# Two transformer layers with softmax attention, Laplace attention and routed experts

A Trainium2 kernel in raw Bass, and a series of changes to it. Each change is traced through the code, then its result is given.

Each of the four compute engines runs a `Fori` loop over the rounds, and inside it walks the same step list `LAYER0` for the first layer, then a fixed sequence for the second. TensorE fills five PSUM buffers: `misc`, `pair`, the accumulator `acc`, and the two-slot rings `ring1` and `ring2`; ScalarE and VectorE read them out, and Pool forms masks, sums and expert inputs in SBUF. Apart from `acc`, each fill has an index, its place in `MISC`, `PAIR`, `RING1` or `RING2` or, for the second layer's ring units, an offset behind them such as `R_FFN`, and the semaphores named full and free count fills and releases up to that index. SBUF buffers such as `kmask`, `qrep`, `negmax` and `xe` rotate over two or three slots, and a slot is rewritten after a wait that covers its last reader. The sync queue loads inputs and weights and stores `out_tm`, ordered by semaphores.

## The inputs

The reference program's inputs, by name, type and shape:

~~~text
L0_attn_x: float32 [8, 512, 128]
L0_attn_ln_gamma: float32 [128]
L0_attn_ln_beta: float32 [128]
L0_attn_w_qkv: float32 [128, 384]
L0_attn_b_qkv: float32 [384]
L0_attn_w_out: float32 [128, 128]
L0_attn_b_out: float32 [128]
L0_ffn_wq: float32 [128, 128]
L0_ffn_wk: float32 [128, 128]
L0_ffn_wv: float32 [128, 128]
L0_ffn_wp: float32 [128, 128]
L0_ffn_wo: float32 [128, 128]
L0_ffn_ln1_g: float32 [128]
L0_ffn_ln1_b: float32 [128]
L0_ffn_ln2_g: float32 [128]
L0_ffn_ln2_b: float32 [128]
L0_ffn_sel_w: float32 [128, 32]
L0_ffn_keys: float32 [32, 128, 128]
L0_ffn_values: float32 [32, 128, 128]
L1_attn_Wqk: float32 [128, 128]
L1_attn_bqk: float32 [128]
L1_attn_gamma: float32 [2, 128]
L1_attn_beta: float32 [2, 128]
L1_attn_Wv: float32 [128, 128]
L1_attn_bv: float32 [128]
L1_attn_rel_emb: float32 [32, 1]
L1_ffn_ln_w: float32 [128]
L1_ffn_ln_b: float32 [128]
L1_ffn_router_w: float32 [128, 8]
L1_ffn_gate_w: float32 [8, 128, 256]
L1_ffn_up_w: float32 [8, 128, 256]
L1_ffn_down_w: float32 [8, 256, 128]
L1_ffn_sh_gate: float32 [128, 256]
L1_ffn_sh_up: float32 [128, 256]
L1_ffn_sh_down: float32 [256, 128]
~~~

## The kernel

This version passes the check below. Parts that the changes do not touch are left out, as marked.

~~~python
from contextlib import ExitStack
import numpy as np
import concourse.bass as bass
from concourse import mybir
ALU = mybir.AluOpType
ACT = mybir.ActivationFunctionType
AX = mybir.AxisListType
F32 = mybir.dt.float32
F32R = mybir.dt.float32r
U32 = mybir.dt.uint32
P = 128
TT = 4
T = P * TT
HD = 8
HG = 4
NG = 4
E0, TOPK = 32, 4
E1 = 8
EPS = 1e-5
STEPS = 44
MAX_BUCKETS, MAX_DISTANCE = 32, 128
ERF_P = 0.3275911
ERF_A = (0.254829592, -0.284496736, 1.421413741, -1.453152027, 1.061405429)
def group_steps(cur):
    steps = []
    for n in range(16):
        def at(*slots):
            return n in slots
        if at(15) and cur + 1 < 2 * NG:
            steps.append(("shift", cur + 1, 0))
        if cur >= 0:
            steps.append(("prob", cur, n))
        if cur >= 1 and at(1):
            steps.append(("pv", cur - 1, 3))
        if cur >= 1 and at(2):
            steps.append(("acc", cur - 1, 0))
        if cur + 2 == NG and at(0):
            steps.append(("proj", 1, 0))
        if cur + 2 < 2 * NG and at(2 if cur >= 0 else 12):
            steps.append(("rep", cur + 2, 0))
        if 0 <= cur + 1 < NG:
            if at(0, 3, 6, 9):
                steps.append(("rot", cur + 1, n // 3))
            if at(2, 5, 8, 11):
                steps.append(("rot_split", cur + 1, n // 3))
            steps += [("max", cur + 1, m) for m in range(16) if 3 + m * 12 // 16 == n]
        elif NG <= cur + 1 < 2 * NG:
            steps += [("max", cur + 1, m) for m in range(16) if m * 14 // 16 == n]
        if cur >= 0 and at(5, 9, 13):
            steps.append(("pv", cur, (n - 5) // 4))
        if cur >= 1 and at(5):
            steps.append(("heads", cur - 1, 0))
        if cur == NG:
            steps += [(what, 0, 0) for what, slot in (("onT", 7), ("out", 9), ("ln2_stats", 10), ("ln2_scale", 12))
                      if at(slot)]
        if cur == NG + 1:
            steps += [(what, 0, k) for what, slot, k in
                      [("x2T", 0, 0), ("sel", 2, 0), ("gT", 14, 0)] +
                      [("top4", (3, 5, 6, 7, 8, 9, 10, 11)[k], k) for k in range(8)] if at(slot)]
        if cur >= NG + 2 and n % 2:
            steps += experts(8 * (cur - NG - 2) + n // 2)
    return steps
def experts(e):
    return [("expert", 0, e)] + ([("val", 0, e - 1)] if e else [])
def end_steps():
    steps = [("pv", 2 * NG - 1, 3)]
    last = {17: [("acc", 2 * NG - 1, 0)], 19: [("heads", 2 * NG - 1, 0)], 22: [("onT", 1, 0)], 24: [("out", 1, 0)]}
    for e in range(16, E0):
        steps += experts(e) + last.get(e, [])
    return steps + [("val", 0, E0 - 1)]
LAYER0 = ([("rep", 0, 0)] + [s for cur in range(-1, 2 * NG) for s in group_steps(cur)] + end_steps())
MISC = []
PAIR = []
RING1, RING2 = [], []
for _what, _g, _n in LAYER0:
    if _what == "proj":
        MISC += [f"v{_g}"]
    if _what in ("shift", "heads", "onT", "out"):
        MISC += [f"{_what}{_g}"]
    if _what in ("x2T", "sel", "gT"):
        MISC += [_what]
    if _what in ("proj", "rep"):
        PAIR.append(f"{_what}{_g}")
    if _what == "rot":
        PAIR.append(f"rot{_g}_{_n}")
    if _what == "max":
        RING1.append(f"max{_g * 16 + _n}")
    if _what == "prob":
        RING2.append(f"prob{_g * 16 + _n}")
    if _what == "expert":
        RING1.append(f"key{_n}")
        RING2.append(f"gate{_n}")
MISC += ["moe", "xn1T", "xfT", "router", "v1l", "wT", "zT", "v0", "fin"]
PAIR += ["moe"] + [f"w{e}" for e in range(E1)] + ["proj0"]
R_SIM = len(RING1)
R_FFN = R_SIM + TT
N1 = R_FFN + 2 * (E1 + 1)
R2_QK = len(RING2)
R2_FFN = R2_QK + 1
N2 = R2_FFN + 2 * (E1 + 1)
def build(nc, io, out):
    rounds = io["x"].shape[0]
    ctx = ExitStack()
    with ctx:
        base = (nc.sbuf_base + 63) // 64 * 64
        cursor = [base]
        def at(name, shape, dt, where):
            return nc.alloc_sbuf_tensor_at(name, shape, dt, offset=where)
        def size(shape):
            return int(np.prod(shape[1:])) * 4
        def sb(name, shape, dt=F32):
            t = at(name, shape, dt, cursor[0])
            cursor[0] += (size(shape) + 31) // 32 * 32
            return t
        def region(nbytes, *layouts):
            start = cursor[0]
            got = []
            for layout in layouts:
                here = start
                for name, shape, dt in layout:
                    got.append(at(name, shape, dt, here))
                    here += (size(shape) + 31) // 32 * 32
                assert here - start <= nbytes, (here - start, nbytes)
            cursor[0] += nbytes
            return got
# ... lines 126 to 199 left out
        def bank(name, shape):
            return ctx.enter_context(nc.psum_tensor(name, shape, F32))
# ... lines 202 to 206 left out
        def sem(name):
            return ctx.enter_context(nc.semaphore(name))
# ... lines 209 to 255 left out
        GROUPS = 2 * NG
        ROTS = NG * HG
        LNS = 5
        LAP_STEPS = 2
        FFN_LOADS = 7 * 16
        NM, NP = len(MISC), len(PAIR)
        NA = GROUPS + 1
        N_LOADS = 39
        (C_BQ, C_BK, C_GA, C_BA, C_G1, C_B1, C_G2, C_B2, C_BQK, C_GM0, C_GM1, C_BE0, C_BE1,
         C_LW, C_LB, C_Z) = range(16)
        def col(c):
            return cols[:, c:c + 1]
        def tiles(ap):
            return ap.rearrange("p (t c) -> p t c", t=TT)
        qkT = on_tm[:, :, :].rearrange("p t c -> p (t c)")
        LAP = [0, 4 * P, 7 * P, 9 * P, 10 * P]
        LAP_STD = (0.25 * np.pi) ** 0.5 * 2 ** 0.5
        LAP_MU = 0.5 ** 0.5
        START_MISC, START_PAIR = ["zT", "v0"], ["proj0"]
        def misc_before(it, name):
            return START_MISC.index(name) if it is None else it * NM + len(START_MISC) + MISC.index(name)
        def norms_before(it, n):
            return n if it is None else it * LNS + (n if n >= 2 else n + LNS)
        def pair_before(it, name):
            return START_PAIR.index(name) if it is None else it * NP + len(START_PAIR) + PAIR.index(name)
        START_PROJ = 2 * E1
        START = {1: 2, 3: 3, START_PROJ: 4}
        ERF = (2, 4, 5, 6, 7, 8, 9, 10, 11, 12, 12, 13, 14, 15)
        block = ctx.enter_context(nc.Block())
        @block.sync
        def _(sp):
# ... lines 287 to 316 left out
            def one_round(it, following):
# ... lines 318 to 322 left out
                sp.dma_start(gate_w[:, E1, :], io["sh_gate"]).then_inc(ffn_loaded, 16)
                sp.dma_start(up_w[:, 0:E1, :], io["up_w"].rearrange("e d i -> d e i")).then_inc(ffn_loaded, 16)
                sp.dma_start(up_w[:, E1, :], io["sh_up"]).then_inc(ffn_loaded, 16)
                for a in range(2):
                    sp.dma_start(down_w[:, 0:E1, a, :], io["down_w"][:, a * P:(a + 1) * P, :]
                                 .rearrange("e i h -> i e h")).then_inc(ffn_loaded, 16)
                sp.dma_start(down_w[:, E1, :, :],
                             io["sh_down"].rearrange("(a i) h -> i a h", a=2)).then_inc(ffn_loaded, 16)
                sp.wait_ge(misc_free, misc_before(it, "fin") + 1)
                sp.dma_start(out[it].rearrange("(t p) c -> p t c", p=P), out_tm[:, :, :]).then_inc(out_stored, 16)
# ... lines 333 to 337 left out
        def _(pool):
# ... lines 339 to 347 left out
            def power(it, n):
                pool.wait_ge(var_ready, norms_before(it, n) + 1)
                pool.tensor_tensor(rstd[:, :], var[:, :], neghalf[:, :], ALU.pow).then_inc(rstd_ready, 1)
            power(None, 0)
            power(None, 1)
            with pool.Fori(0, rounds) as it:
                pool.wait_ge(round_done, it * 4 + 4)
                for what, g, n in LAYER0:
# ... lines 356 to 359 left out
                    elif what == "rep":
                        pool.wait_ge(pair_free, pair_before(it, f"rep{g}") + 1)
                        if g >= 3:
                            pool.wait_ge(ring2_full, it * N2 + RING2.index(f"prob{(g - 2) * 16 - 1}") + 1)
                        pool.tensor_tensor(pool_spare[:, :], neghalf[:, 0:1], neghalf[:, 0:1], ALU.add)
                        for h in range(HG):
# ... lines 366 to 368 left out
                    elif what == "rot":
                        pool.wait_ge(pair_free, pair_before(it, f"rot{g}_{n}") + 1)
                        pool.tensor_tensor(rot_a[:, k % 2, :], rot_a[:, k % 2, :], rot_b[:, k % 2, :],
                                           ALU.add).then_inc(usum_ready, 1)
# ... lines 373 to 378 left out
                def expert_input(e):
                    pool.wait_ge(pair_free, pair_before(it, f"w{e}") + 1)
                    x_e = xe[:, (e + 1) % 2, :]
                    pool.tensor_tensor(x_e, xfT[:, :], x_e, ALU.mult).then_inc(xe_ready, 1)
                def settle():
                    pool.tensor_tensor(pool_spare[:, :], neghalf[:, 0:1], neghalf[:, 0:1], ALU.add)
                def lap(n):
                    if n == 0:
                        pool.wait_ge(labs_ready, it + 1)
                        settle()
                        pool.tensor_scalar(lt[:, :], la[:, :], ERF_P, 1.0, ALU.mult, ALU.add).then_inc(lap_step, 1)
                        return
                    pool.wait_ge(lap_step, it * LAP_STEPS + n)
                    if n == 1:
                        pool.wait_ge(lrec_ready, it + 1)
                    settle()
                    pool.tensor_scalar(la[:, :], lt[:, :], ERF_A[4], 1.0, ALU.mult, ALU.mult).then_inc(lap_step, 1)
# ... lines 396 to 406 left out
        def _(act):
# ... lines 408 to 414 left out
            def project(it, a):
                act.wait_ge(pair_full, pair_before(it, f"proj{a}") + 1)
                act.activation(q_hi[:, :], pair[:, 0, :], ACT.Identity, bias=col(C_BQ if a else C_Z))
                act.activation(k_hi[:, :], pair[:, 1, :], ACT.Identity, bias=col(C_BK if a else C_Z))\
                    .then_inc(hi_ready, 1)
            act.wait_ge(round_done, 4)
            project(None, 0)
            with act.Fori(0, rounds) as it:
                act.wait_ge(round_done, it * 4 + 4)
                def misc_filled(name):
                    return misc_before(it, name) + 1
                for what, g, n in LAYER0:
# ... lines 427 to 429 left out
                    elif what == "rep":
                        act.wait_ge(pair_full, pair_before(it, f"rep{g}") + 1)
                        if g >= 1:
                            act.wait_ge(mask_ready, it * GROUPS + g)
                        act.activation(qrep[0:96, g % 3, :], pair[0:96, 0, :], ACT.Copy)
                        act.activation(krep[0:96, :], pair[0:96, 1, :], ACT.Copy).then_inc(pair_free, 1)
                    elif what == "prob":
                        i = g * 16 + n
                        r = RING2.index(f"prob{i}")
                        act.wait_ge(ring2_full, it * N2 + r + 1)
                        if i >= 8:
                            act.wait_ge(pv_done, it * (4 * GROUPS) + i // 4 - 1)
                        act.activation(probs[:, i % 8, :], ring2[:, r % 2, :], ACT.Exp,
                                       scale=float(HD) ** -0.5).then_inc(ring2_free, 1)
                    elif what == "rot_split":
                        k = g * HG + n
                        act.wait_ge(usum_ready, it * ROTS + k + 1)
                        act.activation(u_hi[:, HG * b + n, :], rot_a[:, k % 2, :], ACT.Copy).then_inc(uhi_ready, 1)
                    elif what == "shift":
                        act.wait_ge(misc_full, misc_filled(f"shift{g}"))
                        act.activation(qrep[96:P, g % 3, :], misc[0:32, :], ACT.Copy).then_inc(misc_free, 1)
                    elif what == "acc":
                        act.wait_ge(pv_done, it * (4 * GROUPS) + 4 * (g + 1))
                        if g >= 1:
                            act.wait_ge(misc_full, misc_filled(f"heads{g - 1}"))
                        act.activation(o_sb[:, :], acc[:, :], ACT.Copy).then_inc(acc_free, 1)
                    elif what == "onT":
                        act.wait_ge(misc_full, misc_filled(f"onT{g}"))
                        if g == 0:
                            act.wait_ge(out_stored, it * 16 + 16)
                        act.activation(tiles(out_tm[:, :, :].rearrange("p t c -> p (t c)")), tiles(misc[:, :]),
                                       ACT.Copy).then_inc(misc_free, 1)
                    elif what == "x2T":
                        act.wait_ge(misc_free, misc_filled("x2T"))
                        act.activation(x2_hi[:, :], x2T[:, :], ACT.Copy).then_inc(x2hi_ready, 1)
                    elif what == "sel":
                        act.wait_ge(misc_full, misc_filled("sel"))
                        act.activation(sg0[:, :, :].rearrange("p t e -> p (t e)"), misc[:, 0:TT * E0], ACT.Exp,
                                       scale=-1.0).then_inc(misc_free, 1)
                    elif what == "gT":
                        act.wait_ge(misc_full, misc_filled("gT"))
                        act.activation(gT[:, :], misc[0:64, :], ACT.Copy).then_inc(misc_free, 1)
                    elif what == "expert":
                        r = RING2.index(f"gate{n}")
                        act.wait_ge(ring2_full, it * N2 + r + 1)
                        if n >= 2:
                            act.wait_ge(ring1_free, it * N1 + RING1.index(f"key{n - 2}") + 1)
                        act.activation(gate_bc[:, n % 2, :], ring2[:, r % 2, :], ACT.Copy).then_inc(ring2_free, 1)
                act.wait_ge(pair_full, pair_before(it, "moe") + 1)
                act.activation(o_sb[:, :], pair[:, 1, :], ACT.Copy).then_inc(pair_free, 1)
                act.wait_ge(misc_full, misc_filled("xn1T"))
                act.activation(xn1T[:, :], misc[:, :], ACT.Copy).then_inc(misc_free, 1)
                act.wait_ge(ring2_full, it * N2 + R2_QK + 1)
                act.activation(qkT, ring2[:, R2_QK % 2, :], ACT.Silu, bias=col(C_BQK)).then_inc(ring2_free, 1)
                def gate_unit(i):
                    act.wait_ge(ring2_full, it * N2 + R2_FFN + i + 1)
                    if i >= 2:
                        act.wait_ge(ring1_free, it * N1 + R_FFN + i - 1)
                    act.activation(sg[:, i % 2, :], ring2[:, (R2_FFN + i) % 2, :], ACT.Silu).then_inc(ring2_free, 1)
                act.wait_ge(top1_ready, it + 1)
                act.activation(sc1[:, :], m81[:, :, 0], ACT.Sigmoid).then_inc(top1exp_ready, 1)
                gate_unit(0)
                gate_unit(1)
                act.wait_ge(misc_free, misc_filled("v1l"))
                act.activation(v1[:, :, :], v1[:, :, :], ACT.Silu).then_inc(v1_ready, 1)
                act.wait_ge(misc_full, misc_filled("wT"))
                act.activation(wT[:, :], misc[0:16, :], ACT.Copy).then_inc(misc_free, 1)
                def weights_bc(e):
                    act.wait_ge(pair_full, pair_before(it, f"w{e}") + 1)
                    if e >= 2:
                        act.wait_ge(ring1_full, it * N1 + R_FFN + 2 * (e - 1) + 2)
                    act.activation(xe[:, (e + 1) % 2, :], pair[:, 0, :], ACT.Copy).then_inc(pair_free, 1)
                weights_bc(0)
                act.wait_ge(ring1_free, it * N1 + R_FFN)
                act.activation(la[:, :], lz[:, :], ACT.Abs).then_inc(labs_ready, 1)
                act.activation(lp[:, :], lz[:, :], ACT.Square).then_inc(lsq_ready, 1)
                for i in range(2, 2 * (E1 + 1)):
                    if i % 2 == 0 and i // 2 < E1:
                        weights_bc(i // 2)
                    gate_unit(i)
                    if i == 5:
                        act.wait_ge(lsq_ready, it + 1)
                        act.activation(lp[:, :], lp[:, :], ACT.Exp, scale=-1.0).then_inc(lexp_ready, 1)
                    if i == START_PROJ:
                        project(it, 0)
                act.wait_ge(down_done, it * (2 * (E1 + 1)) + 2 * (E1 + 1))
                act.activation(o_sb[:, :], acc[:, :], ACT.Copy).then_inc(acc_free, 1)
                act.drain().then_inc(round_done, 1)
        @block.tensor
        def _(pe):
            pe.wait_ge(w_loaded, N_LOADS * 16)
            pe.transpose(misc[:, 0:P], pm_f[:, :], ident[:, :]).then_inc(pe_prep, 1)
            pe.wait_ge(dve_prep, 2)
            for g in range(NG):
                pe.matmul(pair[:, 0, g * P:(g + 1) * P], strip[:, g, 4:8, :], q_hi[:, 0:P], start=True, stop=False)
                ins = pe.matmul(pair[:, 0, g * P:(g + 1) * P], strip[:, g, 5:9, :], q_lo[:, 0:P],
                                start=False, stop=True)
            ins.then_inc(pe_prep, 1)
            pe.drain().then_inc(round_done, 1)
            def misc_turn(it, name):
                if it is not None or START_MISC.index(name):
                    pe.wait_ge(misc_free, misc_before(it, name))
            def transposed(it, src_tm, name):
                misc_turn(it, name)
                for t in range(TT):
                    ins = pe.transpose(misc[:, t * P:(t + 1) * P], src_tm[:, t * P:(t + 1) * P], ident[:, :])
                ins.then_inc(misc_full, 1)
            def flat(ap):
                return ap[:, :, :].rearrange("p t c -> p (t c)")
            def token_major(it, name, lhs, rhs, width):
                misc_turn(it, name)
                for t in range(TT):
                    ins = pe.matmul(misc[:, t * width:(t + 1) * width], lhs[:, t * P:(t + 1) * P], rhs,
                                    start=True, stop=True)
                ins.then_inc(misc_full, 1)
            def project(it, a):
                hT = hT0 if a else hT1
                if it is not None:
                    pe.wait_ge(pair_free, pair_before(it, f"proj{a}"))
                pe.matmul(pair[:, 0, :], w_att[:, 1 - a, 0:P], hT[:, :], start=True, stop=True)
                pe.matmul(pair[:, 1, :], w_att[:, 1 - a, P:2 * P], hT[:, :], start=True, stop=True)\
                    .then_inc(pair_full, 1)
                token_major(it, f"v{a}", hT, w_att[:, 1 - a, 2 * P:3 * P], P)
            def start(it):
                pe.wait_ge(z_ready, 1 if it is None else it * 4 + 5)
                transposed(it, flat(z_tm), "zT")
            def start_project(it):
                pe.wait_ge(misc_free, misc_before(it, "zT") + 1)
                project(it, 0)
# ... lines 559 to 561 left out
            with pe.Fori(0, rounds) as it:
                pe.wait_ge(round_done, it * 4 + 4)
                def pair_turn(name):
                    pe.wait_ge(pair_free, pair_before(it, name))
                for what, g, n in LAYER0:
                    b = g % 2
# ... lines 568 to 585 left out
                    elif what == "max":
                        h, t = n // TT, n % TT
                        r = RING1.index(f"max{g * 16 + n}")
                        if n == 0:
                            pe.wait_ge(pair_free, pair_before(it, f"rep{g}") + 1)
                            pe.wait_ge(mask_ready, it * GROUPS + g + 1)
                        if rel and t == 0:
                            pe.wait_ge(uhi_ready, it * ROTS + g * HG + h + 1)
                        if r >= 2:
                            pe.wait_ge(ring1_free, it * N1 + r - 1)
                        ins = pe.matmul(ring1[:, r % 2, :], q[0:96, t * P:(t + 1) * P],
                                        kmask[0:96, HG * (g % 3) + h, :], start=True, stop=not rel)
                        if rel:
                            ins = pe.matmul(ring1[:, r % 2, :], u_hi[:, HG * b + h, t * P:(t + 1) * P],
                                            pos_hi[:, :], start=False, stop=True)
                        ins.then_inc(ring1_full, 1)
                    elif what == "shift":
                        pe.wait_ge(ring1_free, it * N1 + RING1.index(f"max{g * 16 + 15}") + 1)
                        misc_turn(it, f"shift{g}")
                        for t in range(TT):
                            ins = pe.transpose(misc[0:32, t * P:(t + 1) * P], negmax[:, b, t, :], ident[:, :])
                        ins.then_inc(misc_full, 1)
                    elif what == "prob":
                        t, h = n // HG, n % HG
                        r = RING2.index(f"prob{g * 16 + n}")
                        if n == 0:
                            pe.wait_ge(misc_free, misc_before(it, f"shift{g}") + 1)
                            if rel:
                                pe.wait_ge(ulo_ready, it * ROTS + (g + 1) * HG)
                        if r >= 2:
                            pe.wait_ge(ring2_free, it * N2 + r - 1)
                        keys = slice(t * P, (t + 1) * P)
                        ins = pe.matmul(ring2[:, r % 2, :], kmask[:, HG * (g % 3) + h, keys], q,
                                        start=True, stop=not rel)
                        if rel:
# ... lines 621 to 624 left out
                            ins = pe.matmul(ring2[:, r % 2, :], pos_hi[:, keys], u_lo[:, HG * b + h, :],
                                            start=False, stop=True)
                        ins.then_inc(ring2_full, 1)
                    elif what == "pv":
                        pe.wait_ge(ring2_free, it * N2 + RING2.index(f"prob{g * 16 + HG * n + HG - 1}") + 1)
                        if n == 0:
                            pe.wait_ge(misc_free, misc_before(it, "v1") + 1 if g >= NG else it * NM + len(START_MISC))
                            if g >= 1:
                                pe.wait_ge(acc_free, it * NA + g)
# ... lines 634 to 656 left out
                    elif what == "expert":
                        if n == 0:
                            pe.wait_ge(x2lo_ready, it + 1)
                            pe.wait_ge(misc_free, misc_before(it, "gT") + 1)
                        r = RING2.index(f"gate{n}")
                        pe.wait_ge(ring2_free, it * N2 + r - 1)
                        pe.matmul(ring2[:, r % 2, :], pick[:, n:n + 1].to_broadcast([64, P]), gT[:, :],
                                  start=True, stop=True).then_inc(ring2_full, 1)
                        r = RING1.index(f"key{n}")
                        pe.wait_ge(ring1_free, it * N1 + r - 1)
                        pe.matmul(ring1[:, r % 2, :], keys_hi[:, n, :], x2_hi[:, :], start=True, stop=False)
                        pe.matmul(ring1[:, r % 2, :], keys_hi[:, n, :], x2_lo[:, :], start=False, stop=False)
                        pe.matmul(ring1[:, r % 2, :], keys_lo[:, n, :], x2_hi[:, :], start=False, stop=True)\
                            .then_inc(ring1_full, 1)
                    elif what == "val":
                        pe.wait_ge(ring1_free, it * N1 + RING1.index(f"key{n}") + 1)
                        if n == 0:
                            pair_turn("moe")
                        pe.matmul(pair[:, 1, :], vals[:, n, :], hmoe[:, n % 2, :], start=n == 0, stop=n == E0 - 1)\
                            .then_inc(val_done if n < E0 - 1 else pair_full, 1)
                pe.wait_ge(pair_free, pair_before(it, "moe") + 1)
                transposed(it, o_sb, "moe")
                pe.wait_ge(z_ready, it * 4 + 3)
                transposed(it, flat(xn), "xn1T")
                pe.wait_ge(z_ready, it * 4 + 4)
                transposed(it, flat(z1), "xfT")
                token_major(it, "router", xfT, w_rt[:, :], E1)
                pe.wait_ge(ring2_free, it * N2 + R2_QK - 1)
                pe.matmul(ring2[:, R2_QK % 2, :], w_l1[:, 0, :], xn1T[:, :], start=True, stop=True)\
                    .then_inc(ring2_full, 1)
                token_major(it, "v1l", xn1T, w_l1[:, 1, :], P)
                def gate_up(e, gates, ups):
                    w = e - 1 if e else E1
                    if e and gates:
                        pe.wait_ge(xe_ready, it * E1 + e)
                    src_e = xe[:, e % 2, :] if e else xfT[:, :]
                    for a in range(2):
                        i = 2 * e + a
                        half = slice(a * P, (a + 1) * P)
                        if gates:
                            pe.wait_ge(ring2_free, it * N2 + R2_FFN + i - 1)
                            pe.matmul(ring2[:, (R2_FFN + i) % 2, :], gate_w[:, w, half], src_e,
                                      start=True, stop=True).then_inc(ring2_full, 1)
                        if ups:
                            pe.wait_ge(ring1_free, it * N1 + R_FFN + i - 1)
                            pe.matmul(ring1[:, (R_FFN + i) % 2, :], up_w[:, w, half], src_e,
                                      start=True, stop=True).then_inc(ring1_full, 1)
                pe.wait_ge(ffn_loaded, it * FFN_LOADS + FFN_LOADS)
                gate_up(0, True, False)
                pe.wait_ge(q1_ready, it + 1)
                for jt in range(TT):
                    i = R_SIM + jt
                    pe.wait_ge(ring1_free, it * N1 + i - 1)
                    pe.matmul(ring1[:, i % 2, 0:T - jt * P], k1T[:, jt * P:(jt + 1) * P], q1T[:, jt * P:T],
                              start=True, stop=True).then_inc(ring1_full, 1)
                gate_up(0, False, True)
                pe.wait_ge(w_ready, it + 1)
                misc_turn(it, "wT")
                for t in range(TT):
                    ins = pe.transpose(misc[0:16, t * P:(t + 1) * P], whl[:, t, :], ident[:, :])
                ins.then_inc(misc_full, 1)
                pe.wait_ge(misc_free, misc_before(it, "wT") + 1)
                def weight(e):
                    pair_turn(f"w{e}")
                    pe.matmul(pair[:, 0, :], pick1[:, e:e + 1].to_broadcast([16, P]), wT[:, :],
                              start=True, stop=True).then_inc(pair_full, 1)
                def down(e):
                    for a in range(2):
                        i = 2 * e + a
                        pe.wait_ge(ring1_free, it * N1 + R_FFN + i + 1)
                        if i == 0:
                            pe.wait_ge(acc_free, it * NA + GROUPS)
                        pe.matmul(acc[:, :], down_w[:, e - 1 if e else E1, a, :], hm[:, i % 2, :],
                                  start=i == 0, stop=i == 2 * E1 + 1).then_inc(down_done, 1)
                weight(0)
                for e in range(1, E1 + 1):
                    if e < E1:
                        weight(e)
                    gate_up(e, True, True)
                    down(e - 1)
                    if e == 1:
                        start(it)
                    if e == 8:
                        pe.wait_ge(attn_ready, it + 1)
                        pe.wait_ge(v1_ready, it + 1)
                        for jt in reversed(range(TT)):
                            pe.matmul(acc[:, jt * P:T], v1[:, jt, :], lz[:, LAP[jt]:LAP[jt + 1]],
                                      start=False, stop=False)
                    if 2 * e == START_PROJ:
                        start_project(it)
                down(E1)
                pe.wait_ge(acc_free, it * NA + GROUPS + 1)
                transposed(it, o_sb, "fin")
                pe.drain().then_inc(round_done, 1)
        @block.vector
        def _(dve):
            steps, now = [0], [None]
            def prep(ins):
                steps[0] += 1
                ins.then_inc(dve_step, 1)
                dve.wait_ge(dve_step, steps[0])
            prep(dve.memset(cols[:, C_Z:C_Z + 1], 0.0))
            prep(dve.memset(strip[:, :, :, :].bitcast(F32), 0.0))
            dve.wait_ge(w_loaded, N_LOADS * 16)
            for blk in (0, 1, 4, 6):
                prep(dve.tensor_copy(strip[:, :, blk, :], ident[:, :].rearrange("p (g c) -> p g c", g=NG)))
            prep(dve.tensor_copy(pick[0:32, :], ident[0:32, 0:32]))
            prep(dve.tensor_copy(pick[32:64, :], ident[32:64, 32:64]))
            prep(dve.tensor_tensor(pick1[:, :], ident[0:16, 0:E1], ident[0:16, E1:2 * E1], ALU.add))
            dve.wait_ge(act_prep, 1)
            dve.tensor_tensor(pos_lo[:, :], pos_f[:, :], pos_hi[:, :].bitcast(F32), ALU.subtract)\
                .then_inc(dve_prep, 1)
            dve.wait_ge(act_prep, 2)
            dve.tensor_tensor(q_lo[:, 0:P], misc[:, 0:P], q_hi[:, 0:P].bitcast(F32), ALU.subtract)\
                .then_inc(dve_prep, 1)
            prep(dve.tensor_scalar(prep_t[:, :], biasl[:, :], 0.0, relb[:, 0:1], ALU.is_equal, ALU.mult))
            for n in range(1, MAX_BUCKETS):
                prep(dve.tensor_scalar(prep_e[:, :], biasl[:, :], float(n), relb[:, n:n + 1],
# ... lines 775 to 791 left out
            def chain(ins):
                steps[0] += 1
                ins.then_inc(dve_step, 1)
                dve.wait_ge(dve_step, steps[0] if now[0] is None else now[0] * STEPS + BEFORE + steps[0])
            def settle():
                dve.memset(spare[:, :], 0.0)
            def misc_filled(name):
                dve.wait_ge(misc_full, misc_before(now[0], name) + 1)
            def norm_stats(src_tm):
                for t in range(TT):
                    ins = dve.bn_stats(stat[:, t, :], src_tm[:, t, :])
                chain(ins)
                settle()
                for t in range(TT):
                    ins = dve.bn_aggr(mv[:, t, :], stat[:, t, :])
                chain(ins)
                dve.tensor_scalar(var[:, :], mv[:, :, 1], EPS, None, ALU.add).then_inc(var_ready, 1)
            def norm_scale(n, src_tm, dst_tm):
                dve.wait_ge(rstd_ready, norms_before(now[0], n) + 1)
                for t in range(TT):
                    ins = dve.tensor_scalar(dst_tm[:, t, :], src_tm[:, t, :], mv[:, t, 0:1], rstd[:, t:t + 1],
                                            ALU.subtract, ALU.mult)
                return ins
            def layer_norm(n, src_tm, dst_tm):
                norm_stats(src_tm)
                return norm_scale(n, src_tm, dst_tm)
            def project(a):
                dve.wait_ge(pair_full, pair_before(now[0], f"proj{a}") + 1)
                dve.wait_ge(hi_ready, 1 if now[0] is None else now[0] * 2 + (2 if a else 3))
                dve.scalar_tensor_tensor(q_lo[:, :], pair[:, 0, :], col(C_BQ if a else C_Z),
                                         q_hi[:, :].bitcast(F32), ALU.add, ALU.subtract)
                dve.scalar_tensor_tensor(k_lo[:, :], pair[:, 1, :], col(C_BK if a else C_Z),
                                         k_hi[:, :].bitcast(F32), ALU.add, ALU.subtract).then_inc(pair_free, 1)
                misc_filled(f"v{a}")
                v = misc[:, :].rearrange("p (t h d) -> p t h d", t=TT, d=HD)
# ... lines 827 to 833 left out
            def start(n):
                if n == 0:
                    dve.wait_ge(x_loaded, 16 if now[0] is None else now[0] * 16 + 32)
                    norm_stats(x_in)
                elif n == 1:
                    chain(norm_scale(0, x_in, xn))
                    norm_stats(xn)
                elif n == 2:
                    norm_scale(1, xn, z_tm).then_inc(z_ready, 1)
                elif n == 3:
                    misc_filled("zT")
                    dve.tensor_scalar(hT0[:, :], misc[:, :], col(C_GA), col(C_BA), ALU.mult, ALU.add)
                    dve.tensor_scalar(hT1[:, :], misc[:, :], col(C_G1), col(C_B1), ALU.mult, ALU.add)\
                        .then_inc(misc_free, 1)
                else:
                    project(0)
# ... lines 850 to 852 left out
            BEFORE = steps[0]
            steps[0] = 0
            with dve.Fori(0, rounds) as it:
                now[0] = it
                dve.wait_ge(round_done, it * 4 + 4)
                def top4(n):
                    full = [P, TT, TOPK, E0]
                    if n == 0:
# ... lines 861 to 863 left out
                    elif n == 1:
                        dve.wait_ge(misc_free, misc_before(it, "sel") + 1)
                        chain(dve.tensor_scalar(sg0[:, :, :], sg0[:, :, :], 1.0, None, ALU.add))
                        chain(dve.reciprocal(sg0[:, :, :], sg0[:, :, :]))
# ... lines 868 to 897 left out
                for what, g, n in LAYER0:
# ... lines 899 to 901 left out
                    elif what == "rot":
                        k = g * HG + n
                        dve.wait_ge(pair_full, pair_before(it, f"rot{g}_{n}") + 1)
                        if k >= 2:
                            dve.wait_ge(ulo_ready, it * ROTS + k - 1)
                        dve.tensor_tensor(rot_a[:, k % 2, :], pair[:, 0, :], cos_t[:, :], ALU.mult)
                        dve.tensor_tensor(rot_b[:, k % 2, :], pair[:, 1, :], sin_t[:, :], ALU.mult)\
                            .then_inc(pair_free, 1)
                    elif what == "max":
                        h, t = n // TT, n % TT
                        r = RING1.index(f"max{g * 16 + n}")
                        dve.wait_ge(ring1_full, it * N1 + r + 1)
                        if n == 0 and g >= 2:
                            misc_filled(f"shift{g - 2}")
                        dve.tensor_reduce(negmax[:, b, t, h:h + 1], ring1[:, r % 2, :], AX.X, ALU.max,
                                          negate=True).then_inc(ring1_free, 1)
                    elif what == "heads":
                        misc_filled(f"heads{g}")
# ... lines 920 to 1041 left out
_INS = {"x": "L0_attn_x", "ga": "L0_attn_ln_gamma", "ba": "L0_attn_ln_beta", "w_qkv": "L0_attn_w_qkv",
# ... lines 1043 to 1071 left out
def kernel(**inputs):
    import concourse.bacc as _bacc
    from concourse.bass_utils import run_bass_kernel_spmd as _run
    nc = _bacc.Bacc("TRN2", target_bir_lowering=False, num_devices=1)
    arrays = {short: np.ascontiguousarray(inputs[name]) for short, name in _INS.items()}
    arrays.update({name: np.ascontiguousarray(a, dtype=np.float32) for name, a in _tables().items()})
    io = {name: nc.dram_tensor(f"in_{name}", a.shape, F32, kind="ExternalInput").ap() for name, a in arrays.items()}
    out = nc.dram_tensor("out_0", arrays["x"].shape, F32, kind="ExternalOutput").ap()
    build(nc, io, out)
    r = _run(nc, [{f"in_{name}": a for name, a in arrays.items()}], core_ids=[0])
    return r.results[0]["out_0"]
~~~

## The check

Each version is built for the chip and then run in the instruction-level simulator with its race detector on. The run must end, and the outputs must be finite and agree with the reference within bounds. A version can fail by a data race (a PSUM bank conflict among them), a semaphore race, a deadlock, NaN or inf, wrong values, a read of memory that it has not written, or a refusal by the build. The simulator fills memory that was never written with NaN and refuses most reads of bytes that still belong to an earlier tile.

## Change 1, to the kernel above

~~~diff
--- before.py
+++ after.py
@@ -504,8 +504,6 @@
                 act.activation(la[:, :], lz[:, :], ACT.Abs).then_inc(labs_ready, 1)
                 act.activation(lp[:, :], lz[:, :], ACT.Square).then_inc(lsq_ready, 1)
                 for i in range(2, 2 * (E1 + 1)):
-                    if i % 2 == 0 and i // 2 < E1:
-                        weights_bc(i // 2)
                     gate_unit(i)
                     if i == 5:
                         act.wait_ge(lsq_ready, it + 1)
@@ -688,7 +686,7 @@
                 def gate_up(e, gates, ups):
                     w = e - 1 if e else E1
                     if e and gates:
-                        pe.wait_ge(xe_ready, it * E1 + e)
+                        pe.wait_ge(pair_free, pair_before(it, f"w{w}") + 1)
                     src_e = xe[:, e % 2, :] if e else xfT[:, :]
                     for a in range(2):
                         i = 2 * e + a
~~~

ScalarE's loop over the later expert units no longer calls `weights_bc` for experts 1 to 7, and in `gate_up` TensorE waits on `pair_free` for `w{w}` instead of on `xe_ready`. Two things are to be checked: whether `pair_free` still reaches every count that the waits for `w1` to `w7` name, and whether `xe` holds the finished product for its expert when the `gate_up` matmuls read it.

Each fill of `pair` is counted by its place in `PAIR`. `weight(e)` fills `w{e}` after `pair_turn(f"w{e}")`, and the Copy in `weights_bc(e)` releases it with `.then_inc(pair_free, 1)`. Only `weights_bc(0)` is still called. `weight(1)` needs the release of `w0` and proceeds; `weight(2)` needs the release of `w1`, which nobody gives, and the next fill that is still released, `proj0`, stands later on the same queue. TensorE would stop there, in iteration 2.

An earlier fault lies in iteration 1. `gate_up(1, True, True)` now waits for `pair_free` at `pair_before(it, "w0") + 1`, which says that ScalarE has copied the bare weight into `xe[:, 1, :]`. `expert_input(0)` on Pool starts at the same count and rewrites that slot in place with `pool.tensor_tensor(x_e, xfT[:, :], x_e, ALU.mult)`, signalling its end on `xe_ready`.

TensorE no longer waits on `xe_ready`, and its `ring2_free` wait counts ScalarE's reads. The first gate matmul therefore reads `xe[:, 1, :]` unordered against Pool's write, a data race met before `weight(2)`.

Verdict: it fails with a data race.

Result: the version failed with a data race.

~~~text
RaceCondition: Single-core race (core 0)
READ(xe_129) without proper synchronization with prior op WRITE(xe_129) which is Pool instruction #91, but this READ is only synchronized with Pool instructions through #88.
Prior Instruction I-507 :  PL TensorTensor wait:S[pair_free]>=R[Pool_tmp_504] out=[dt.float32@xe_129_set+512:[[1024, 128], [1, 512]]] in=[dt.float32@xfT_117_set:[[512, 128], [1, 512]], dt.float32@xe_129_set+512:[[1024, 128], [1, 512]]] op=AluOpType.mult  update:S[xe_ready]++1
Current Instruction I-4318 :  PE Matmult wait:S[ring2_free]>=R[PE_tmp_4315] out=[dt.float32@ring2_set+512:[[1024, 128], [1, 512]]] in=[dt.float32@xe_129_set+512:[[1024, 128], [1, 512]], dt.float32@gate_w_138_set:[[2304, 128], [1, 128]]] start_tensor_calc=True stop_tensor_calc=True tile_size=(128, 128) tile_position=(0, 0)  update:S[ring2_full]++1
~~~

## Change 2, to the kernel above

~~~diff
--- before.py
+++ after.py
@@ -21,54 +21,52 @@
 MAX_BUCKETS, MAX_DISTANCE = 32, 128
 ERF_P = 0.3275911
 ERF_A = (0.254829592, -0.284496736, 1.421413741, -1.453152027, 1.061405429)
-def group_steps(cur):
-    steps = []
-    for n in range(16):
-        def at(*slots):
-            return n in slots
-        if at(15) and cur + 1 < 2 * NG:
-            steps.append(("shift", cur + 1, 0))
-        if cur >= 0:
-            steps.append(("prob", cur, n))
-        if cur >= 1 and at(1):
-            steps.append(("pv", cur - 1, 3))
-        if cur >= 1 and at(2):
-            steps.append(("acc", cur - 1, 0))
-        if cur + 2 == NG and at(0):
-            steps.append(("proj", 1, 0))
-        if cur + 2 < 2 * NG and at(2 if cur >= 0 else 12):
-            steps.append(("rep", cur + 2, 0))
-        if 0 <= cur + 1 < NG:
-            if at(0, 3, 6, 9):
-                steps.append(("rot", cur + 1, n // 3))
-            if at(2, 5, 8, 11):
-                steps.append(("rot_split", cur + 1, n // 3))
-            steps += [("max", cur + 1, m) for m in range(16) if 3 + m * 12 // 16 == n]
-        elif NG <= cur + 1 < 2 * NG:
-            steps += [("max", cur + 1, m) for m in range(16) if m * 14 // 16 == n]
-        if cur >= 0 and at(5, 9, 13):
-            steps.append(("pv", cur, (n - 5) // 4))
-        if cur >= 1 and at(5):
-            steps.append(("heads", cur - 1, 0))
-        if cur == NG:
-            steps += [(what, 0, 0) for what, slot in (("onT", 7), ("out", 9), ("ln2_stats", 10), ("ln2_scale", 12))
-                      if at(slot)]
-        if cur == NG + 1:
-            steps += [(what, 0, k) for what, slot, k in
-                      [("x2T", 0, 0), ("sel", 2, 0), ("gT", 14, 0)] +
-                      [("top4", (3, 5, 6, 7, 8, 9, 10, 11)[k], k) for k in range(8)] if at(slot)]
-        if cur >= NG + 2 and n % 2:
-            steps += experts(8 * (cur - NG - 2) + n // 2)
-    return steps
-def experts(e):
-    return [("expert", 0, e)] + ([("val", 0, e - 1)] if e else [])
-def end_steps():
-    steps = [("pv", 2 * NG - 1, 3)]
-    last = {17: [("acc", 2 * NG - 1, 0)], 19: [("heads", 2 * NG - 1, 0)], 22: [("onT", 1, 0)], 24: [("out", 1, 0)]}
-    for e in range(16, E0):
-        steps += experts(e) + last.get(e, [])
-    return steps + [("val", 0, E0 - 1)]
-LAYER0 = ([("rep", 0, 0)] + [s for cur in range(-1, 2 * NG) for s in group_steps(cur)] + end_steps())
+def layer0_steps():
+    slots = [[] for _ in range(16 * (2 * NG + 2))]
+    def put(slot, what, g=0, n=0):
+        slots[slot + 16].append((what, g, n))
+    for g in range(2 * NG):
+        put(16 * g - 1, "shift", g)
+    for g in range(2 * NG):
+        for n in range(16):
+            put(16 * g + n, "prob", g, n)
+    put(PLAIN_PROJ, "proj", 1)
+    for g in range(2 * NG):
+        if g:
+            put(REP[g], "rep", g)
+    for g in range(NG):
+        for h in range(HG):
+            put(16 * (g - 1) + ROT[h], "rot", g, h)
+            put(16 * (g - 1) + ROT[h] + 2, "rot_split", g, h)
+    for g in range(2 * NG):
+        for m in range(16):
+            put(MAX[g][0] + m * MAX[g][1] // 16, "max", g, m)
+    for g in range(2 * NG):
+        for t in range(TT):
+            put(16 * g + PV[t], "pv", g, t)
+        put(16 * g + PV[3] + 1, "acc", g)
+        put(16 * g + HEADS, "heads", g)
+    for slot, what, n in GATING:
+        put(16 * NG + slot, what, 0, n)
+    for e in range(E0):
+        put(16 * NG + EXPERT[e], "expert", 0, e)
+        if e:
+            put(16 * NG + EXPERT[e], "val", 0, e - 1)
+    put(16 * NG + EXPERT[E0 - 1], "val", 0, E0 - 1)
+    put(16 * NG + PLAIN_OUT, "onT", 1)
+    put(16 * NG + PLAIN_OUT + 1, "out", 1)
+    return [("rep", 0, 0)] + [step for slot in slots for step in slot]
+PLAIN_PROJ = 32
+REP = (None, -4, 2, 18, 34, 48, 65, 82)
+ROT = (0, 3, 6, 9)
+MAX = ((-13, 12), (3, 12), (19, 12), (35, 12), (48, 8), (56, 8), (70, 14), (88, 14))
+PV = (5, 9, 13, 17)
+HEADS = 21
+GATING = ([(7, "onT", 0), (9, "out", 0), (10, "ln2_stats", 0), (12, "ln2_scale", 0), (16, "x2T", 0),
+           (18, "sel", 0), (30, "gT", 0)] + [(16 + (3, 5, 6, 7, 8, 9, 10, 11)[k], "top4", k) for k in range(8)])
+EXPERT = [33 + 2 * e if e < 16 else 64 + (e - 16) // 2 for e in range(E0)]
+PLAIN_OUT = 71
+LAYER0 = layer0_steps()
 MISC = []
 PAIR = []
 RING1, RING2 = [], []
~~~

The step list `LAYER0` is now built by `layer0_steps` from slot tables, with some `rep`, `max`, `expert` and closing steps in other positions. Two things are to be checked: whether every wait in the new order depends only on steps that the other engines can already reach, and whether `kmask`, `qrep` and `negmax` are rewritten by the moved `rep` and `max` steps only after their last readers.

The four compute engines walk one `LAYER0`, and `MISC`, `PAIR`, `RING1` and `RING2` are indexed from it, so a wait can be met when the step it names stands earlier. `rep` 5, 6 and 7 stand at slots 48, 65 and 82. `max` of groups 4 to 7 runs over 48–55, 56–63, 70–83 and 88–101: after its own `rep`, and before its `shift` at 63, 79, 95 or 111. The closing `pv`, `acc`, `heads`, `onT` and `out` stand at 129, 130, 133, 135 and 136, in order of dependence.

`kmask` and `qrep` rotate on `g % 3`. For `rep` 5, 6 and 7 Pool's `ring2_full` wait names prob 47, 63 and 79, at those slots; ScalarE has waited for the same units before its `qrep` Copy. The Trainium skill's TensorE page has matmuls complete in program order, so the old group's `max` reads are over too.

`negmax` alternates on `b`. `max` 5, 6 and 7 begin with `misc_filled(f"shift{g - 2}")`, naming shifts at 47, 63 and 79, ahead of 56, 70 and 88.

Verdict: it passes the check.

Result: the version passed the check.

## Change 3, to the kernel above

~~~diff
--- before.py
+++ after.py
@@ -716,6 +716,7 @@
                     ins = pe.transpose(misc[0:16, t * P:(t + 1) * P], whl[:, t, :], ident[:, :])
                 ins.then_inc(misc_full, 1)
                 pe.wait_ge(misc_free, misc_before(it, "wT") + 1)
+                pe.wait_ge(ffn_loaded, it * FFN_LOADS + FFN_LOADS)
                 def weight(e):
                     pair_turn(f"w{e}")
                     pe.matmul(pair[:, 0, :], pick1[:, e:e + 1].to_broadcast([16, P]), wT[:, :],
@@ -726,22 +727,27 @@
                         pe.wait_ge(ring1_free, it * N1 + R_FFN + i + 1)
                         if i == 0:
                             pe.wait_ge(acc_free, it * NA + GROUPS)
-                        pe.matmul(acc[:, :], down_w[:, e - 1 if e else E1, a, :], hm[:, i % 2, :],
-                                  start=i == 0, stop=i == 2 * E1 + 1).then_inc(down_done, 1)
+                        pe.matmul(acc[:, :], down_w[:, e, a, :], hm[:, i % 2, :], start=i == 0, stop=False)\
+                            .then_inc(down_done, 1)
                 weight(0)
-                for e in range(1, E1 + 1):
+                for e in range(E1 + 1):
+                    if e + 1 < E1:
+                        weight(e + 1)
                     if e < E1:
-                        weight(e)
-                    gate_up(e, True, True)
-                    down(e - 1)
-                    if e == 1:
+                        pe.wait_ge(pair_free, pair_before(it, f"w{e}") + 1)
+                    src_e = xe[:, e % 2, :] if e < E1 else xfT[:, :]
+                    for a in range(2):
+                        i = 2 * e + a
+                        pe.wait_ge(ring2_free, it * N2 + R2_FFN + i - 1)
+                        pe.matmul(ring2[:, (R2_FFN + i) % 2, :], gate_w[:, e, a * P:(a + 1) * P], src_e,
+                                  start=True, stop=True).then_inc(ring2_full, 1)
+                        pe.wait_ge(ring1_free, it * N1 + R_FFN + i - 1)
+                        pe.matmul(ring1[:, (R_FFN + i) % 2, :], up_w[:, e, a * P:(a + 1) * P], src_e,
+                                  start=True, stop=True).then_inc(ring1_full, 1)
+                    if e:
+                        down(e - 1)
+                    if e == 4:
                         start(it)
-                    if e == 8:
-                        pe.wait_ge(attn_ready, it + 1)
-                        pe.wait_ge(v1_ready, it + 1)
-                        for jt in reversed(range(TT)):
-                            pe.matmul(acc[:, jt * P:T], v1[:, jt, :], lz[:, LAP[jt]:LAP[jt + 1]],
-                                      start=False, stop=False)
                     if 2 * e == START_PROJ:
                         start_project(it)
                 down(E1)
~~~

TensorE's expert loop now runs the routed experts first and the shared one last, waits on `pair_free` instead of `xe_ready`, moves `start`, and drops the `v1` by `lz` matmuls. Two things are to be checked: whether the `xe` slot read for expert `e` holds that expert's finished product, and whether each unit of `ring1` and `ring2` is filled exactly once per round.

Both writers of `xe` choose the slot by `(e + 1) % 2`: ScalarE in `weights_bc(e)`, and Pool in `expert_input(e)`. Expert 0 therefore lives in slot 1. The new loop reads `xe[:, e % 2, :]`, which for `e = 0` is slot 0, the place of expert 1.

In iteration 0 TensorE issues `weight(1)`, then waits for `pair_free` at `pair_before(it, "w0") + 1`, which `weight(1)` had already needed, and for a `ring2_free` count from units before the expert loop. ScalarE can start `weights_bc(1)`, the first writer of slot 0, only after `weight(1)` has raised `pair_full`, and no TensorE wait ahead of the first gate matmul names that Copy. So in round 0 the first gate matmul reads bytes that `xe` has never written.

The rings hold a second fault. `gate_up(0, True, False)` and `gate_up(0, False, True)` still fill units 0 and 1, and the loop adds 9 × 2 more: 20 fills for the 18 units per ring. That surplus begins with this very matmul, whose operand read is refused first.

Verdict: it reads memory that it has not written, or goes out of bounds.

Result: the version read memory that it had not written, or went out of bounds.

~~~text
RuntimeError: Attempt to read data for sbuf tensor xe_129 (id: 86) accessed memory that's potentially conflicting with
  - hmoe_105 (line 108, 
~~~
